# A change to a kernel

A Trainium2 kernel in raw Bass. Each change is traced through the code before it is run; then its result is given, and at the end why.

## The inputs

From the reference program:

~~~python
kernel_name = 'mk_seq_preln_d1_jaxref_r4_85541d'
_drawn_inputs = setup_inputs
def setup_inputs(seed: int=0):
    np.random.seed(seed)
    _w = jnp.asarray
    def _L0_attn_setup():
        import jax, jax.numpy as jnp
        import numpy as np
        B, T, D, H = (64, 128, 256, 256)
        key = jax.random.key(seed)
        k1, k2, k3 = jax.random.split(key, 3)
        scale = 0.02
        return {'x': jax.random.normal(k1, (B, T, D), dtype=jnp.float32), 'Wi': jax.random.normal(k2, (H, D), dtype=jnp.float32) * scale, 'bi': jnp.zeros((H,), dtype=jnp.float32), 'Wh': jax.random.normal(k3, (H, H), dtype=jnp.float32) * scale, 'bh': jnp.zeros((H,), dtype=jnp.float32)}
    _L0_attn_in = _L0_attn_setup()
    def _L0_ffn_setup():
        import jax, jax.numpy as jnp
        import numpy as np
        B, T, D = (4, 512, 256)
        H, DH, E, SEL = (8, 64, 5, 2)
        def _topk_mask(logits, k):
            _, idx = jax.lax.top_k(logits, k)
            return jnp.sum(jax.nn.one_hot(idx, logits.shape[-1], dtype=logits.dtype), axis=-2)
        key = jax.random.key(seed)
        ks = jax.random.split(key, 7)
        s = 0.02
        x = jax.random.normal(ks[0], (B, T, D), dtype=jnp.float32)
        Wq = jax.random.normal(ks[1], (D, H * DH), dtype=jnp.float32) * s
        Wk = jax.random.normal(ks[2], (D, H * DH), dtype=jnp.float32) * s
        Ws = jax.random.normal(ks[3], (D, H * E), dtype=jnp.float32) * s
        Wd = jax.random.normal(ks[4], (D, H * E), dtype=jnp.float32) * s
        Wv = jax.random.normal(ks[5], (E, D, DH), dtype=jnp.float32) * s
        Wo = jax.random.normal(ks[6], (E, DH, D), dtype=jnp.float32) * s
        return {'x': x, 'Wq': Wq, 'Wk': Wk, 'Ws': Ws, 'Wd': Wd, 'Wv': Wv, 'Wo': Wo}
    _L0_ffn_in = _L0_ffn_setup()
    _d = {'L0_attn_x': _L0_attn_in['x'], 'L0_attn_Wi': _L0_attn_in['Wi'], 'L0_attn_bi': _L0_attn_in['bi'], 'L0_attn_Wh': _L0_attn_in['Wh'], 'L0_attn_bh': _L0_attn_in['bh'], 'L0_ffn_Wq': _L0_ffn_in['Wq'], 'L0_ffn_Wk': _L0_ffn_in['Wk'], 'L0_ffn_Ws': _L0_ffn_in['Ws'], 'L0_ffn_Wd': _L0_ffn_in['Wd'], 'L0_ffn_Wv': _L0_ffn_in['Wv'], 'L0_ffn_Wo': _L0_ffn_in['Wo']}
    _x0 = _d['L0_attn_x']
    _d['L0_attn_x'] = jax.random.normal(jax.random.fold_in(jax.random.key(seed), 1), (2, 2048, 256), dtype=_x0.dtype)
    del _x0
    return _d
def setup_inputs(seed=0):
    import zlib
    import numpy as np
    out = dict(_drawn_inputs(seed))
    spreads = {'L0_attn_bi': (0.0, 0.1), 'L0_attn_bh': (0.0, 0.1)}
    factors = {'L0_ffn_Wq': 8.0,
     'L0_ffn_Wk': 8.0,
     'L0_ffn_Ws': 7.448,
     'L0_ffn_Wd': 5.795,
     'L0_ffn_Wv': 2.752,
     'L0_ffn_Wo': 2.773}
    for name, (base, spread) in spreads.items():
        noise = np.random.default_rng([zlib.crc32(name.encode()), seed]).standard_normal(out[name].shape)
        drawn = base * np.exp(spread * noise) if base else spread * noise
        out[name] = jnp.asarray(drawn.astype(out[name].dtype))
    for name, factor in factors.items():
        out[name] = (out[name] * factor).astype(out[name].dtype)
    return out
~~~

## The kernel

This version passes the check below. Parts that the changes do not touch are left out, as marked.

~~~python
from contextlib import ExitStack
import concourse.bass as bass
from concourse import mybir
F32 = mybir.dt.float32
F32R = mybir.dt.float32r
I32 = mybir.dt.int32
ALU = mybir.AluOpType
ACT = mybir.ActivationFunctionType
AX = mybir.AxisListType
RMAX = bass.bass_isa.ReduceOp.max
P = 128
B, T, D = 2, 2048, 256
DC = D // P
H, DH, E, SEL = 8, 64, 5, 2
EPS = 1e-5
C = P // B
L = T // C
WARM = 16
TOLERANCE = 2.0 ** -21
JT = T // P
XV = E * DH
GL = 2 * H * E
PAIRS = H // 2
def build(nc, x, wi_t, wh_t, bi, bh, wq, wk, w_tok, wo, out):
    dram = {
        name: nc.dram_tensor(name, shape, F32, kind="Internal").ap()
# ... lines 27 to 32 left out
    with ExitStack() as ctx:
        ident = ctx.enter_context(nc.sbuf_tensor("ident", [P, P], F32))
        gates = ctx.enter_context(nc.sbuf_tensor("gates", [P, B * JT, 2 * H, E], F32))
        prepare(nc, dram, x, wi_t, wh_t, bi, bh, w_tok, ident, gates)
        attend(nc, dram, wq, wk, wo, ident, gates, out)
def rsqrt(v, link, y, var, tmp, tmp_bits, var_bits, y_bits):
    link(v.tensor_scalar(tmp_bits, var_bits, 1, None, ALU.logical_shift_right))
    link(v.tensor_scalar(y_bits, tmp_bits, -1.0, float(0x5F3759DF), ALU.mult, ALU.add))
    for _ in range(4):
        link(v.tensor_tensor(tmp, y, y, ALU.mult))
        link(v.tensor_tensor(tmp, tmp, var, ALU.mult))
        link(v.tensor_scalar(tmp, tmp, -0.5, 1.5, ALU.mult, ALU.add))
        link(v.tensor_tensor(y, y, tmp, ALU.mult))
def prepare(nc, dram, x, wi_t, wh_t, bi, bh, w_tok, ident, gates):
    with ExitStack() as ctx:
        def sb(name, shape, dt=F32):
            return ctx.enter_context(nc.sbuf_tensor(name, shape, dt))
        def psum(name):
            return ctx.enter_context(nc.psum_tensor(name, [P, 512], F32))
        def sem(name):
            return ctx.enter_context(nc.semaphore(name))
# ... lines 54 to 90 left out
        G = L // 4
        GROUPS = [2, 3, 0, 1]
        PAIR_ORDER = [j for g in GROUPS for j in range(g * G // 2, (g + 1) * G // 2)]
        count = [0]
        def logit_of(t):
            return logit[:, (t % B) * JT + t // B].rearrange("p g e -> p (g e)")
        def link(ins):
            count[0] += 1
            ins.then_inc(dve, 1)
            nc.vector.wait_ge(dve, count[0])
        def statistics(lo, n):
# ... lines 102 to 107 left out
            link(v.tensor_tensor(a, a, a, ALU.mult))
            link(v.tensor_scalar(mean[:, s], mean[:, s], 0.5, None, ALU.mult))
            link(v.tensor_scalar(b2, b2, 1.0 / D, EPS, ALU.mult, ALU.add))
            link(v.scalar_tensor_tensor(var[:, s], a, 0.25, b2, ALU.mult, ALU.add))
            rsqrt(v, link, rstd[:, s], var[:, s], a, a.bitcast(I32), var[:, s].bitcast(I32),
                  rstd[:, s].bitcast(I32))
        with nc.Block() as block:
            @block.sync
            def _(sp):
                for n, g in enumerate(GROUPS):
                    sp.dma_start(x_sb[:, g * G:(g + 1) * G, :], x_rows[:, g * G:(g + 1) * G, :]
                                 ).then_inc(x_in[n], 16)
                    if n == 0:
                        sp.dma_start(wi_sb[:], wi_t.rearrange("(k p) h -> p k h", p=P)).then_inc(w_in, 16)
                        sp.dma_start(wh_sb[:], wh_t.rearrange("(k p) h -> p k h", p=P)).then_inc(w_in, 16)
                        sp.dma_start(bias2[:, 0, :], bi).then_inc(w_in, 16)
                        sp.dma_start(bias2[:, 1, :], bh).then_inc(w_in, 16)
                sp.dma_start(w_tok_sb[:], w_tok.rearrange("(k p) n -> p k n", p=P)).then_inc(w_tok_in, 16)
                for t in range(B * JT):
                    sp.wait_ge(tok_out, t + 1)
                    sp.dma_start(dram["xv_dram"][t % B, t // B], tok_sb[:, t % 2, 0:XV]
                                 ).then_inc(xv_stored[t % 2], 16)
                sp.wait_ge(added, L)
                for b in range(B):
                    sp.dma_start(dram["x1_dram"][b].rearrange("(s c) d -> c s d", c=C),
                                 x_sb[b * C:(b + 1) * C, :, :]).then_inc(stored, 16)
                sp.dma_start(dram["x2t_dram"], x2_t).then_inc(stored, 16)
                sp.wait_ge(stored, 16 * (B + 1))
                for p in range(2):
                    sp.wait_ge(xv_stored[p], 16 * B * JT // 2)
            @block.gpsimd
            def _(pool):
                nc.gpsimd.memset(ident[:], 0.0).then_inc(ident_zero, 1)
                pool.wait_ge(ident_zero, 1)
                nc.gpsimd.affine_select(out=ident[:], in_=ident[:], compare_op=ALU.not_equal, fill=1.0,
                                        base=0, pattern=[[-1, P]], channel_multiplier=1).then_inc(ident_ok, 1)
                pool.wait_ge(mismatch, 1)
                nc.gpsimd.partition_all_reduce(worst[:, 1:2], worst[:, 0:1], P, RMAX).then_inc(reduced, 1)
                for e in range(E):
                    nc.gpsimd.memset(rank[:, :, :, e], float(e)).then_inc(ranks_zero, 1)
                for t in range(B * JT):
                    pool.wait_ge(tok_out, t + 1)
                    nc.gpsimd.tensor_copy(logit_of(t), tok_sb[:, t % 2, XV:XV + GL]
                                          ).then_inc(logits_out, 1)
            @block.vector
            def _(dve_eng):
                v = nc.vector
                link(v.memset(h_t[:, :, 0, :], 0.0))
                def normalise1(half):
                    for n in (2 * half, 2 * half + 1):
                        g = GROUPS[n]
                        dve_eng.wait_ge(x_in[n], 16)
                        for s in range(g * G, (g + 1) * G):
                            link(v.bn_stats(st[:, s, :], x_sb[:, s, :]))
                    lo = GROUPS[2 * half] * G
                    statistics(lo, 2 * G)
                    for s in range(lo, lo + 2 * G):
                        v.tensor_scalar(xn[:, s, :], x_sb[:, s, :], mean[:, s:s + 1], rstd[:, s:s + 1],
                                        ALU.subtract, ALU.mult).then_inc(norm1, 1)
# ... lines 167 to 175 left out
                def start_states(steps):
                    dve_eng.wait_ge(h_ready, 2 * steps)
                    for k in range(DC):
                        last = v.tensor_copy(
                            h_t[:, k, 0, :].rearrange("p (b c) -> p b c", b=B)[:, :, 1:C],
                            h_t[:, k, L, :].rearrange("p (b c) -> p b c", b=B)[:, :, 0:C - 1])
                        last.then_inc(started, 1)
# ... lines 183 to 189 left out
                v.tensor_reduce(worst[:, 0:1], diff[:].rearrange("p k b c -> p (k b c)"), AX.X, ALU.max,
                                apply_absolute_value=True).then_inc(mismatch, 1)
                dve_eng.wait_ge(reduced, 1)
                v.tensor_scalar(flag[:], worst[:, 1:2], TOLERANCE, None, ALU.is_gt).then_inc(flagged, 1)
                dve_eng.wait_ge(flagged, 1)
                again = v.value_load(flag[0:1, 0:1], min_val=0, max_val=1)
# ... lines 196 to 212 left out
                for d in range(1, E):
# ... lines 214 to 216 left out
                    link(v.tensor_tensor(rank[:, :, :, d:E], rank[:, :, :, d:E], gt, ALU.subtract))
                v.tensor_scalar(rank[:], rank[:], SEL - 0.5, None, ALU.is_lt).then_inc(compared, 1)
                dve_eng.wait_ge(compared, 1)
                v.tensor_copy(gates[:, :, H:2 * H, :], rank[:, :, H:2 * H, :])
                sig = logit[:, :, 0:H, :]
                dve_eng.wait_ge(exp_done, 1)
                link(v.tensor_scalar(sig, sig, 1.0, None, ALU.add))
                link(v.reciprocal(sig, sig))
                link(v.tensor_tensor(gates[:, :, 0:H, :], rank[:, :, 0:H, :], sig, ALU.mult))
            @block.tensor
            def _(pe):
                def transpose_pair(n, j, normed, done):
                    for s2 in range(2):
                        for k in range(DC):
                            last = nc.tensor.transpose(
                                normed[n % 2][:, (2 * k + s2) * P:(2 * k + s2 + 1) * P],
                                xn[:, 2 * j + s2, k * P:(k + 1) * P], ident[:])
                    last.then_inc(done, 1)
                def transposes1(lo, hi):
                    for n in range(lo, hi):
                        pe.wait_ge(norm1, 2 * n + 2)
                        if n >= 2 and n - 1 <= L // 4:
                            pe.wait_ge(tp1_act, n - 1)
                        elif n >= 2:
                            pe.wait_ge(tp1_dve, n - 1 - L // 4)
                        transpose_pair(n, PAIR_ORDER[n], tp, tp1)
                def x_part(q, s, alone=False):
                    for m in range(DC):
                        for k in range(DC):
                            last = nc.tensor.matmul(z[q % 2][m][:, 0:P], wi_sb[:, k, m * P:(m + 1) * P],
                                                    xn_t[:, k, s, :], start=(k == 0),
                                                    stop=alone and k == DC - 1)
                        if alone:
                            last.then_inc(z_ready, 1)
                def h_part(parity, steps, slot):
                    for k in range(DC):
                        pe.wait_ge(h_ready, steps * 2 - 1 + k)
                        for m in range(DC):
                            last = nc.tensor.matmul(z[parity][m][:, 0:P], wh_sb[:, k, m * P:(m + 1) * P],
                                                    h_t[:, k, slot, :], start=False, stop=(k == DC - 1))
                            if k == DC - 1:
                                last.then_inc(z_ready, 1)
                def sweep(steps):
                    with pe.Fori(0, L // 2 - 1) as i:
                        h_part(0, i * 2 + steps, i * 2)
                        x_part(1, i * 2 + 1)
                        h_part(1, i * 2 + (steps + 1), i * 2 + 1)
                        x_part(0, i * 2 + 2)
                    h_part(0, steps + (L - 2), L - 2)
                    x_part(1, L - 1)
                    h_part(1, steps + (L - 1), L - 1)
# ... lines 268 to 270 left out
                pe.wait_ge(tp1_act, L // 4)
                x_part(0, L - WARM, alone=True)
                x_part(1, L - WARM + 1)
                with pe.Fori(0, WARM // 2 - 1) as i:
# ... lines 275 to 296 left out
                def back_to_rows(s):
                    if s >= 2:
                        pe.wait_ge(added, s - 1)
                    for k in range(DC):
                        last = nc.tensor.transpose(tp[s % 2][:, k * P:(k + 1) * P], h_t[:, k, s + 1, :],
                                                   ident[:])
                    last.then_inc(back, 1)
# ... lines 304 to 326 left out
            def _(act):
                for n in range(L // 4):
                    act.wait_ge(tp1, n + 1)
                    nc.scalar.activation(xn_t[:, :, 2 * PAIR_ORDER[n]:2 * PAIR_ORDER[n] + 2, :],
                                         tp[n % 2][:].rearrange("p (k s n) -> p k s n", k=DC, s=2),
                                         ACT.Copy).then_inc(tp1_act, 1)
                act.wait_ge(bias_ok, 1)
                def step(parity, steps, slot):
                    for m in range(DC):
                        act.wait_ge(z_ready, steps * 2 + m + 1)
                        nc.scalar.activation(h_t[:, m, slot, :], z[parity][m][:, 0:P], ACT.Tanh,
                                             bias=bias[:, m:m + 1]).then_inc(h_ready, 1)
                with act.Fori(0, WARM // 2) as i:
                    step(0, i * 2, i * 2 + (L - WARM + 1))
                    step(1, i * 2 + 1, i * 2 + (L - WARM + 2))
                with act.Fori(0, L // 2) as i:
                    step(0, i * 2 + WARM, i * 2 + 1)
                    step(1, i * 2 + (WARM + 1), i * 2 + 2)
                act.wait_ge(flagged, 1)
                again = nc.scalar.value_load(flag[0:1, 0:1], min_val=0, max_val=1)
                with act.If(again == 1):
                    with act.Fori(0, C - 1) as r:
                        for s in range(L):
                            step(s % 2, r * L + (WARM + L + s), s + 1)
                for j in range(L // 2):
                    act.wait_ge(tp2, j + 1)
                    for k in range(DC):
                        nc.scalar.activation(
                            x2_t[:, k, :, j * P:(j + 1) * P].rearrange("p b (s c) -> p b s c", s=2),
                            tk[j % 2][:, 2 * k * P:2 * (k + 1) * P].rearrange("p (s b c) -> p b s c", s=2, b=B),
                            ACT.Copy).then_inc(tp2_out, 1)
                    for b in range(B):
                        t = 2 * j + b
                        act.wait_ge(tok, t + 1)
                        if t >= 2:
                            act.wait_ge(logits_out, t - 1)
                            act.wait_ge(xv_stored[t % 2], 16 * (t // 2))
                        nc.scalar.activation(tok_sb[:, t % 2, :], z[0][b][:, 0:XV + GL], ACT.Copy
                                             ).then_inc(tok_out, 1)
                act.wait_ge(compared, 1)
                nc.scalar.activation(logit[:, :, 0:H, :], logit[:, :, 0:H, :], ACT.Exp, scale=-1.0
                                     ).then_inc(exp_done, 1)
SCALE = DH ** -0.5
CH = 512
NCH = T // CH
ROWS = 2 * JT
UNITS = JT // 2
PBUF = 3
LAG_T = 2
LAG_AV = 6
AV_STEPS = JT // 4
HEAD = LAG_AV
FIRST_SLOTS = range(0, HEAD)
OWN_SLOTS = range(HEAD, ROWS)
NEXT_SLOTS = range(ROWS, ROWS + HEAD)
PROJECTED = [(0, True), (1, True), (2, True), (0, False), (1, False), (2, False), (3, False), (3, True)]
PROJ_SLOT = {9: 0, 17: 1, 25: 2}
FIRST_PROJECTED = [(c, q) for q in (False, True) for c in range(NCH)]
LAST_U = UNITS - 2
TURN = ([("e", 0), ("p", 3), ("e", 1), ("p", 4)]
# ... lines 387 to 390 left out
def transposes_in(slot):
    return None if slot < LAG_T or slot in (ROWS, ROWS + 1) else slot - LAG_T
def product_in(slot):
    if slot < HEAD or slot >= ROWS + 4:
        return None, None
    return (UNITS - 1, slot - ROWS) if slot >= ROWS else ((slot - HEAD) // 4, (slot - HEAD) % 4)
def output_in(slot):
    n = slot - LAG_AV - 4
    if slot == ROWS:
        return UNITS - 2
    if slot == ROWS + 4:
        return UNITS - 1
    return n // 4 if 0 <= n and slot < ROWS and n % 4 == 0 else None
def copier(t, g):
    two = t in (ROWS - 2, ROWS - 1) or product_in(t + LAG_T)[0] is None
    return "dve" if g == 1 or (g == 3 and two) else "act"
def buffer_of(r):
    return r % ROWS % PBUF
def former_row(r):
    return max(q for q in range(r) if buffer_of(q) == buffer_of(r))
class Ring:
    def __init__(self, slots, turn=(), projections=(), before=None):
        self.use, self.act, self.dve = {}, {}, {}
        self.before = before.totals() if before else (0, 0, 0)
        for n in projections:
            self.add(("p", n), True, True)
        for slot in slots:
            if slot == ROWS:
                for op in turn:
                    if op[0] == "t":
                        self.add(op, copier(*op[1:]) == "act", copier(*op[1:]) == "dve")
                    elif op[0] == "p":
                        self.add(op, True, True)
            if transposes_in(slot) is not None:
                for g in range(4):
                    who = copier(transposes_in(slot), g)
                    self.add(("t", transposes_in(slot), g), who == "act", who == "dve")
            if slot in PROJ_SLOT:
                self.add(("p", PROJ_SLOT[slot]), True, True)
            if output_in(slot) is not None:
                self.add(("o", output_in(slot)), False, True)
        self.key = {n: key for key, n in self.use.items()}
    def add(self, key, act, dve):
        self.use[key] = len(self.use)
        if act:
            self.act[key] = len(self.act)
        if dve:
            self.dve[key] = len(self.dve)
    def totals(self):
        return len(self.use), len(self.act), len(self.dve)
def attend(nc, dram, wq, wk, wo, ident, gates, out):
    AHEAD = Ring(FIRST_SLOTS, projections=range(2 * NCH))
    BODY = Ring([*OWN_SLOTS, *NEXT_SLOTS], turn=TURN, before=AHEAD)
    A_USE, A_ACT, A_DVE = AHEAD.totals()
    N_USE, N_ACT, N_DVE = BODY.totals()
    assert A_USE % 2 == 0 and N_USE % 2 == 0
    with ExitStack() as ctx:
        def sb(name, shape, dt=F32):
            return ctx.enter_context(nc.sbuf_tensor(name, shape, dt))
        def psum(name, n):
            return ctx.enter_context(nc.psum_tensor(name, [P, n], F32))
        def sem(name):
            return ctx.enter_context(nc.semaphore(name))
        xc = sb("xc", [P, NCH, DC, CH])
        w_pair = sb("w_pair", [P, DC, 2, P])
        q_s = sb("q_s", [P, 2, T], F32R)
        k_s = sb("k_s", [P, 2, 2, T], F32R)
        q_low = sb("q_low", [P, 2, CH], F32R)
        probs = sb("probs", [P, PBUF, T])
        probs_t = sb("probs_t", [P, 2, JT, 2, 2 * P])
# ... lines 461 to 472 left out
        wo_sb = sb("wo_sb", [P, 3, D])
        s_ps = [psum(f"s_ps{c}", 2 * CH) for c in range(2)]
        ring = [psum(f"ring{p}", CH) for p in range(2)]
        av = [psum(f"av{p}", CH) for p in range(2)]
        acc_t = q_low[:].bitcast(F32).rearrange("p a n -> p (a n)")[:, 0:2 * 3 * P].rearrange(
            "p (a c n) -> p a c n", a=2, c=3)
        last = xc[:].rearrange("p c k n -> p (c k n)").rearrange("p (j d) -> p j d", d=D)
        x_in, w_in, wo_in = [sem(f"x_in_{c}") for c in range(NCH)], sem("w_pair_in"), sem("wo_in")
        used, act_out, dve_out = sem("used"), sem("act_out"), sem("dve_out")
        k_in, q_in = [sem(f"k_in{c}") for c in range(NCH // 2)], [sem(f"q_in{c}") for c in range(NCH)]
        scored, s_out, exp_out = sem("scored"), sem("s_out"), sem("exp_out")
        av_done, av_out = sem("av_done"), sem("av_out")
        xv_in, v_mixed, v_in = [sem("xv_in0"), sem("xv_in1")], sem("v_mixed"), sem("v_in")
        dve, pool_chain = sem("dve_chain2"), sem("pool_chain")
        gated, acc_zero = sem("gated"), sem("acc_zero")
        x1_in, projected, finished, out_in = sem("x1_in"), sem("projected"), sem("finished"), sem("out_in")
        class Counts:
            def __init__(self, eng, ring_no, b=None, hp=None):
                self.eng, self.ring, self.b = eng, ring_no, b
                self.p = None if b is None else b * PAIRS + hp
            def wait(self, semaphore, n, per_pair, per_seq=0, before=0):
                v = n + before
                if self.p is not None:
                    v = self.p * per_pair + v
                    if per_seq:
                        v = v + self.b * per_seq
                self.eng.wait_ge(semaphore, v)
            def used(self, key):
                self.wait(used, self.ring.use[key] + 1, N_USE, JT, self.ring.before[0])
            def act_copied(self, key):
                self.wait(act_out, self.ring.act[key] + 1, N_ACT, JT, self.ring.before[1])
            def dve_copied(self, key):
                self.wait(dve_out, self.ring.dve[key] + 1, N_DVE, 0, self.ring.before[2])
            def copied(self, key):
                if key in self.ring.dve:
                    self.dve_copied(key)
                else:
                    self.act_copied(key)
            def row_copied(self, t):
                self.act_copied(("t", t, 2 if copier(t, 3) == "dve" else 3))
                self.dve_copied(("t", t, 3 if copier(t, 3) == "dve" else 1))
        with nc.Block() as block:
            @block.sync
            def _(sp):
                def load_weights(head_pair):
                    for n, w in enumerate((wk, wq)):
                        sp.dma_start(w_pair[:, :, n, :],
                                     w.rearrange("(k p) n -> p k n", p=P)[:, :, bass.ds(head_pair * P, P)]
                                     ).then_inc(w_in, 16)
                def load_chunk(seq, c):
                    sp.dma_start(xc[:, c], dram["x2t_dram"][:, :, bass.ds(seq, 1), c * CH:(c + 1) * CH]
                                 .rearrange("p k o n -> p k (o n)")).then_inc(x_in[c], 16)
                def load_values(seq, n):
                    sp.dma_start(xv_c[:, n % 2],
                                 dram["xv_dram"][bass.ds(seq, 1), 2 * n:2 * n + 2]
                                 .rearrange("o j p (e k) -> p (o j) e k", e=E)).then_inc(xv_in[n % 2], 16)
                def other_halves(projection):
                    c, is_query = projection
                    top, bottom = slice(0, DH), slice(DH, P)
                    if is_query:
                        cs = slice(c * CH, (c + 1) * CH)
                        for h, to, of in ((0, bottom, top), (1, top, bottom)):
                            sp.dma_start(q_s[to, h, cs].bitcast(F32), q_low[of, c % 2, :].bitcast(F32)
                                         ).then_inc(q_in[c], 16)
                    elif c % 2:
                        cs = slice((c - 1) * CH, (c + 1) * CH)
                        for h, to, of in ((0, bottom, top), (1, top, bottom)):
                            sp.dma_start(k_s[to, :, h, cs].bitcast(F32), k_s[of, :, h, cs].bitcast(F32)
                                         ).then_inc(k_in[c // 2], 16)
                load_weights(0)
                load_chunk(0, 0)
                for n in range(2):
                    load_values(0, n)
                for c in range(1, NCH):
                    load_chunk(0, c)
                sp.dma_start(wo_sb[:, 0:2, :], wo[0:2 * P].rearrange("(c p) d -> p c d", p=P)).then_inc(wo_in, 16)
                sp.dma_start(wo_sb[0:DH, 2, :], wo[2 * P:XV]).then_inc(wo_in, 16)
                for n in range(2, UNITS):
                    for m in range(*((0, 4) if n == 2 else (n + 1, n + 2) if n < 7 else (0, 0))):
                        sp.wait_ge(dve_out, m + 1)
                        other_halves(FIRST_PROJECTED[m])
                    sp.wait_ge(v_mixed, n - 1)
                    load_values(0, n)
                sp.wait_ge(v_mixed, UNITS)
                sp.dma_start(v_sb[:], v_next[:]).then_inc(v_in, 16)
                with sp.Fori(0, B) as b:
                    with sp.Fori(0, PAIRS) as hp:
                        c = Counts(sp, BODY, b, hp)
                        following = (b * PAIRS + hp + 1) % (B * PAIRS)
                        seq, pair = sp.snap(following // PAIRS), sp.snap(following % PAIRS)
                        for n in range(UNITS):
                            c.wait(v_mixed, n - 1, UNITS, 0, UNITS)
                            load_values(seq, n)
                            if n == 1:
                                load_weights(pair)
                                for chunk in range(NCH):
                                    load_chunk(seq, chunk)
                            if n in (4, 6, 7):
                                m = {4: 0, 6: 1, 7: 2}[n]
                                c.dve_copied(("p", m))
                                other_halves(PROJECTED[m])
                        for m in range(3, 2 * NCH):
                            c.dve_copied(("p", m))
                            other_halves(PROJECTED[m])
                        c.wait(v_mixed, UNITS, UNITS, 0, UNITS)
                        c.wait(av_done, UNITS, UNITS)
                        sp.dma_start(v_sb[:], v_next[:]).then_inc(v_in, 16)
                    for n in range(2):
                        sp.dma_start(last[:, 8 * n:8 * n + 8, :],
                                     dram["x1_dram"][bass.ds(b, 1), n * T // 2:(n + 1) * T // 2]
                                     .rearrange("o (j p) d -> p (o j) d", p=P)).then_inc(x1_in, 16)
                    rows = out.rearrange("b (c s) d -> b s c d", s=L)[bass.ds(b, 1)]
                    for j in range(JT):
                        sp.wait_ge(finished, b * JT + (j + 1))
                        for s2 in range(2):
                            sp.dma_start(rows[0, 2 * j + s2], last[s2 * C:(s2 + 1) * C, j, :]).then_inc(out_in, 16)
                    sp.wait_ge(out_in, b * (32 * JT) + 32 * JT)
            @block.gpsimd
            def _(pool):
                g = nc.gpsimd
                def weigh(n, link):
                    for h in range(2):
                        g_w = gate_v[:, 2 * n:2 * n + 2, h, :].unsqueeze(3).to_broadcast([P, 2, E, DH])
                        link(g.tensor_tensor(mixed[:], xv_c[:, n % 2], g_w, ALU.mult))
                        to = v_next[:, 2 * n:2 * n + 2, h, :]
                        for e in range(1, E):
                            left = mixed[:, :, 0, :] if e == 1 else to
                            ins = g.tensor_tensor(to, left, mixed[:, :, e, :], ALU.add)
                            if h == 0 or e < E - 1:
                                link(ins)
                    ins.then_inc(v_mixed, 1)
                def mix(u, link):
                    for i in range(2):
                        j = 2 * u + i
                        link(g.tensor_tensor(mixed[:], o_rows[:, u % 2, i].unsqueeze(2).to_broadcast([P, 2, E, DH]),
                                             gate_o[:, j].unsqueeze(3).to_broadcast([P, 2, E, DH]), ALU.mult))
                        link(g.tensor_tensor(acc[:, j], acc[:, j], mixed[:, 0], ALU.add))
                        ins = g.tensor_tensor(acc[:, j], acc[:, j], mixed[:, 1], ALU.add)
                        if i == 0:
                            link(ins)
                    ins.then_inc(gated, 1)
                total = [0]
                def link0(ins):
                    total[0] += 1
                    ins.then_inc(pool_chain, 1)
                    pool.wait_ge(pool_chain, total[0])
                g.memset(mixed[:], 0.0).then_inc(gated, 2)
                pool.wait_ge(gated, 2)
                link0(g.tensor_copy(gate_v[:], gates[:, 0:JT, 0:2, :]))
                for n in range(UNITS):
                    pool.wait_ge(xv_in[n % 2], 16 * (n // 2 + 1))
                    weigh(n, link0)
                    pool.wait_ge(v_mixed, n + 1)
                before = total[0]
                LINKS = 2 + 9 * UNITS + 5 * UNITS
                with pool.Fori(0, B) as b:
                    with pool.Fori(0, PAIRS) as hp:
                        c = Counts(pool, BODY, b, hp)
                        following = (b * PAIRS + hp + 1) % (B * PAIRS)
                        seq, pair = pool.snap(following // PAIRS), pool.snap(following % PAIRS)
                        done = [0]
                        def link(ins):
                            done[0] += 1
                            ins.then_inc(pool_chain, 1)
                            c.wait(pool_chain, done[0], LINKS, 0, before)
                        link(g.tensor_copy(gate_o[:], gates[:, bass.ds(b * JT, JT),
                                                            bass.ds(hp * 2 + H, 2), :]))
                        link(g.tensor_copy(gate_v[:], gates[:, bass.ds(seq * JT, JT),
                                                            bass.ds(pair * 2, 2), :]))
                        c.wait(v_in, 16, 16)
                        for n in range(UNITS + 2):
                            if n < UNITS:
                                c.wait(xv_in[n % 2], 16 * (n // 2 + 1), 16 * UNITS // 2, 0, 16 * UNITS // 2)
                                weigh(n, link)
                                c.wait(v_mixed, n + 1, UNITS, 0, UNITS)
                            if n >= 2:
                                u = n - 2
                                if u == 0:
                                    pool.wait_ge(acc_zero, b + 1)
                                c.dve_copied(("o", u))
                                mix(u, link)
                                c.wait(gated, u + 1, UNITS, 0, 2)
                        assert done[0] == LINKS
            @block.vector
            def _(eng):
                v = nc.vector
                def low_parts(projection, src):
                    c, is_query = projection
                    cs = slice(c * CH, (c + 1) * CH)
                    for h in range(2):
                        ps = slice(h * DH, (h + 1) * DH)
                        upper = q_s[ps, h, cs] if is_query else k_s[ps, 0, h, cs]
                        to = q_low[ps, c % 2, :] if is_query else k_s[ps, 1, h, cs]
                        ins = v.tensor_tensor(to, src[ps, :], upper.bitcast(F32), ALU.subtract)
                    ins.then_inc(dve_out, 1)
                def scores_out(c, r, c2):
                    c.wait(scored, 2 * r + c2 + 1, 2 * ROWS)
                    if c2 == 0 and r >= PBUF and ("t", former_row(r), 3) in c.ring.use:
                        c.used(("t", former_row(r), 3))
                    if c2 == 1:
                        c.wait(s_out, 2 * r + 1, 2 * ROWS)
                    v.tensor_scalar(probs[:, buffer_of(r), c2 * T // 2:(c2 + 1) * T // 2], s_ps[c2][:],
                                    -SCALE, least[:, r % ROWS, 0:1] if c2 else None, ALU.mult, ALU.min,
                                    accum_out=least[:, r % ROWS, c2:c2 + 1]).then_inc(s_out, 1)
                def transposed_out(c, t, g):
                    c.used(("t", t, g))
                    u = t // 4
                    if u >= 2:
                        c.wait(av_done, u - 1, UNITS)
                    v.tensor_copy(probs_t[:, u % 2, 4 * g:4 * g + 4, t % 2, (t // 2 % 2) * P:(t // 2 % 2 + 1) * P],
                                  ring[c.ring.use["t", t, g] % 2][:].rearrange("p (j n) -> p j n", n=P)
                                  ).then_inc(dve_out, 1)
                def projection_out(c, n):
                    c.act_copied(("p", n))
                    chunk, is_query = PROJECTED[n]
                    if is_query:
                        c.wait(q_in[(chunk - 2) % NCH], 64 if chunk >= 2 else 32, 32)
                    low_parts(PROJECTED[n], ring[c.ring.use["p", n] % 2])
                def rows_out(c, u):
# ... lines 692 to 700 left out
                                    ring[c.ring.use["o", u] % 2][:, 0:2 * P].rearrange("p (n d) -> p n d", d=DH),
                                    inv[:].unsqueeze(2).to_broadcast([P, 4, DH]), ALU.mult
                                    ).then_inc(dve_out, 1)
                def turn(c):
                    for op in TURN:
                        if op[0] == "p":
                            projection_out(c, op[1])
                        elif op[0] == "t" and copier(*op[1:]) == "dve":
                            transposed_out(c, *op[1:])
                def one_slot(c, slot):
                    t = transposes_in(slot)
                    scores_out(c, slot, 0)
                    if t is not None:
                        transposed_out(c, t, 1)
                    scores_out(c, slot, 1)
                    if t is not None and copier(t, 3) == "dve":
                        transposed_out(c, t, 3)
                    if slot in PROJ_SLOT:
                        projection_out(c, PROJ_SLOT[slot])
                    if output_in(slot) is not None:
                        rows_out(c, output_in(slot))
                c = Counts(eng, AHEAD)
                for n in range(2 * NCH):
                    eng.wait_ge(act_out, n + 1)
                    if n >= NCH + 2:
                        eng.wait_ge(q_in[n - NCH - 2], 32)
                    low_parts(FIRST_PROJECTED[n], ring[n % 2])
                for slot in FIRST_SLOTS:
                    one_slot(c, slot)
                with eng.Fori(0, B) as b:
                    eng.wait_ge(used, b * (PAIRS * N_USE + JT) + A_USE)
                    v.memset(acc[:], 0.0).then_inc(acc_zero, 1)
                    with eng.Fori(0, PAIRS) as hp:
                        c = Counts(eng, BODY, b, hp)
                        for slot in OWN_SLOTS:
                            one_slot(c, slot)
                        turn(c)
                        for slot in NEXT_SLOTS:
                            one_slot(c, slot)
                    eng.wait_ge(x1_in, b * 32 + 32)
                    for j in range(JT):
                        eng.wait_ge(projected, b * JT + (j + 1))
                        v.tensor_tensor(last[:, j, :], av[j % 2][:, 0:D], last[:, j, :], ALU.add
                                        ).then_inc(finished, 1)
            @block.tensor
            def _(pe):
                mm = nc.tensor.matmul
                def project(projection, bank):
                    c, is_query = projection
                    for k in range(DC):
                        ins = mm(bank[:], w_pair[:, k, int(is_query), :], xc[:, c, k, :], start=(k == 0),
                                 stop=(k == DC - 1))
                    ins.then_inc(used, 1)
                def bank_of(c, key):
                    n = c.ring.use[key]
                    if n >= 2:
                        c.copied(c.ring.key[n - 2])
                    elif n == 0:
                        c.wait(act_out, 0, N_ACT, JT, A_ACT)
                        c.wait(dve_out, -1, N_DVE, 0, A_DVE)
                    else:
                        c.wait(dve_out, 0, N_DVE, 0, A_DVE)
                    return ring[n % 2]
                def scores(c, r, c2):
                    h, i = r % 2, r % ROWS // 2
                    pairs = 1 + r // ROWS
                    if r % 8 == 0 and c2 == 0:
                        c.wait(q_in[r % ROWS // 8], 32 * pairs, 32)
                    if r >= 1:
                        c.wait(s_out, 2 * (r - 1) + c2 + 1, 2 * ROWS)
                    if r % ROWS == 0:
                        c.wait(k_in[c2], 32 * pairs, 32)
                    for part in range(2):
                        for n in range(2 * c2, 2 * c2 + 2):
                            ins = mm(s_ps[c2][:, (n % 2) * CH:(n % 2 + 1) * CH], q_s[:, h, i * P:(i + 1) * P],
                                     k_s[:, part, h, n * CH:(n + 1) * CH], start=(part == 0), stop=(part == 1))
                    ins.then_inc(scored, 1)
                def transposes(c, t, g):
                    to = bank_of(c, ("t", t, g))
                    c.wait(exp_out, t + 1, ROWS)
                    for n in range(4):
                        ins = nc.tensor.transpose(to[:, n * P:(n + 1) * P],
                                                  probs[:, buffer_of(t), (4 * g + n) * P:(4 * g + n + 1) * P],
                                                  ident[:])
                    ins.then_inc(used, 1)
                def product(c, u, part, half):
                    if part == 0 and half == 0:
                        if u == 0:
                            c.wait(act_out, 0, N_ACT, JT, A_ACT)
                            c.wait(dve_out, 0, N_DVE, 0, A_DVE)
                            c.wait(v_in, 16, 16)
                        else:
                            c.row_copied(4 * u + 3)
                        if u >= 2:
                            c.wait(av_out, u - 1, UNITS)
                    for j in range(part * AV_STEPS + half * 2, part * AV_STEPS + half * 2 + 2):
                        for h in range(2):
                            ins = mm(av[u % 2][h * DH:(h + 1) * DH, 0:2 * P], v_sb[:, j, h, :],
                                     probs_t[:, u % 2, j, h, :], start=(j == 0), stop=(j == JT - 1))
                    if part == 3 and half == 1:
                        ins.then_inc(av_done, 1)
                def projection(c, n):
                    bank = bank_of(c, ("p", n))
                    if n == 0:
                        c.wait(w_in, 64, 32)
                    c.wait(x_in[PROJECTED[n][0]], 32, 16)
                    project(PROJECTED[n], bank)
                def output(c, u):
                    bank = bank_of(c, ("o", u))
                    c.wait(av_out, u + 1, UNITS)
                    for i in range(2):
                        ins = nc.tensor.transpose(bank[:, i * P:(i + 1) * P],
                                                  o_t[:, u % 2, i * P:(i + 1) * P], ident[:])
                    ins.then_inc(used, 1)
                def turn(c):
                    for op in TURN:
                        if op[0] == "p":
                            projection(c, op[1])
                        elif op[0] == "t":
                            transposes(c, *op[1:])
                        elif op[0] == "av":
                            product(c, LAST_U, *op[1:])
                def one_slot(c, slot):
                    t = transposes_in(slot)
                    u, part = product_in(slot)
                    scores(c, slot, 0)
                    if t is not None:
                        transposes(c, t, 0)
                    if u is not None:
                        product(c, u, part, 0)
                    if t is not None:
                        transposes(c, t, 1)
                    scores(c, slot, 1)
                    if t is not None:
                        transposes(c, t, 2)
                    if u is not None:
                        product(c, u, part, 1)
                    if t is not None:
                        transposes(c, t, 3)
                    if slot in PROJ_SLOT:
                        projection(c, PROJ_SLOT[slot])
                    if output_in(slot) is not None:
                        output(c, output_in(slot))
                pe.wait_ge(w_in, 32)
                for n in range(2 * NCH):
                    if n < NCH:
                        pe.wait_ge(x_in[n], 16)
                    if n >= 2:
                        pe.wait_ge(dve_out, n - 1)
                    project(FIRST_PROJECTED[n], ring[n % 2])
                c = Counts(pe, AHEAD)
                for slot in FIRST_SLOTS:
                    one_slot(c, slot)
                with pe.Fori(0, B) as b:
                    with pe.Fori(0, PAIRS) as hp:
                        c = Counts(pe, BODY, b, hp)
                        for slot in OWN_SLOTS:
                            one_slot(c, slot)
                        turn(c)
                        for slot in NEXT_SLOTS:
                            one_slot(c, slot)
                    pe.wait_ge(wo_in, 32)
                    pe.wait_ge(dve_out, b * (PAIRS * N_DVE) + (PAIRS * N_DVE + A_DVE))
                    pe.wait_ge(act_out, b * (PAIRS * N_ACT + JT) + (PAIRS * N_ACT + A_ACT))
                    for j in range(JT + 1):
                        if j < JT:
                            pe.wait_ge(gated, b * (PAIRS * UNITS) + ((PAIRS - 1) * UNITS + 2 + j // 2 + 1))
                            if j >= 2:
                                pe.wait_ge(act_out, b * (PAIRS * N_ACT + JT) + (PAIRS * N_ACT + A_ACT + j - 1))
                            a = acc[:, j].rearrange("p e d -> p (e d)")
                            for k in range(3):
                                w = P if k < 2 else DH
                                ins = nc.tensor.transpose(ring[j % 2][0:w, k * P:(k + 1) * P],
                                                          a[:, k * P:k * P + w], ident[:])
                            ins.then_inc(used, 1)
                        if j >= 1:
                            i = j - 1
                            pe.wait_ge(act_out, b * (PAIRS * N_ACT + JT) + (PAIRS * N_ACT + A_ACT + i + 1))
                            if i >= 2:
                                pe.wait_ge(finished, b * JT + (i - 1))
                            for k in range(3):
                                w = P if k < 2 else DH
                                ins = mm(av[i % 2][:, 0:D], acc_t[0:w, i % 2, k, :], wo_sb[0:w, k, :],
                                         start=(k == 0), stop=(k == 2))
                            ins.then_inc(projected, 1)
                    pe.wait_ge(finished, b * JT + JT)
            @block.scalar
            def _(act):
                a = nc.scalar.activation
                def upper_parts(projection, src):
                    c, is_query = projection
                    cs = slice(c * CH, (c + 1) * CH)
                    for h in range(2):
                        ps = slice(h * DH, (h + 1) * DH)
                        ins = a(q_s[ps, h, cs] if is_query else k_s[ps, 0, h, cs], src[ps, :], ACT.Copy)
                    ins.then_inc(act_out, 1)
                def exponentials(c, r, half):
                    if half == 0:
                        c.wait(s_out, 2 * r + 2, 2 * ROWS)
                    x = probs[:, buffer_of(r), half * T // 2:(half + 1) * T // 2]
                    ins = a(x, x, ACT.Exp, bias=least[:, r % ROWS, 1:2], scale=-1.0,
                            accum_out=sums[:, r % ROWS, half:half + 1])
                    if half:
                        ins.then_inc(exp_out, 1)
                def transposed_out(c, t, g):
                    c.used(("t", t, g))
                    u = t // 4
                    if u >= 2:
                        c.wait(av_done, u - 1, UNITS)
                    a(probs_t[:, u % 2, 4 * g:4 * g + 4, t % 2, (t // 2 % 2) * P:(t // 2 % 2 + 1) * P],
                      ring[c.ring.use["t", t, g] % 2][:].rearrange("p (j n) -> p j n", n=P), ACT.Copy
                      ).then_inc(act_out, 1)
                def projection_out(c, n):
                    c.used(("p", n))
                    upper_parts(PROJECTED[n], ring[c.ring.use["p", n] % 2])
                def turn(c):
                    for op in TURN:
                        if op[0] == "e":
                            exponentials(c, ROWS - 1, op[1])
                        elif op[0] == "p":
                            projection_out(c, op[1])
                        elif op[0] == "t" and copier(*op[1:]) == "act":
                            transposed_out(c, *op[1:])
                def one_slot(c, slot):
                    r, t = slot - 1, transposes_in(slot)
                    new_row = slot not in (0, ROWS)
                    if new_row:
                        exponentials(c, r, 0)
                    if t is not None:
                        transposed_out(c, t, 0)
                    if new_row:
                        exponentials(c, r, 1)
                    if output_in(slot) is not None:
                        u = output_in(slot)
                        c.wait(av_done, u + 1, UNITS)
                        if u >= 2:
                            c.used(("o", u - 2))
                        a(o_t[:, u % 2, :], av[u % 2][:, 0:2 * P], ACT.Copy).then_inc(av_out, 1)
                    if t is not None:
                        transposed_out(c, t, 2)
                        if copier(t, 3) == "act":
                            transposed_out(c, t, 3)
                    if slot in PROJ_SLOT:
                        projection_out(c, PROJ_SLOT[slot])
                for n in range(2 * NCH):
                    act.wait_ge(used, n + 1)
                    upper_parts(FIRST_PROJECTED[n], ring[n % 2])
                c = Counts(act, AHEAD)
                for slot in FIRST_SLOTS:
                    one_slot(c, slot)
                with act.Fori(0, B) as b:
                    with act.Fori(0, PAIRS) as hp:
                        c = Counts(act, BODY, b, hp)
                        for slot in OWN_SLOTS:
                            one_slot(c, slot)
                        turn(c)
                        for slot in NEXT_SLOTS:
                            one_slot(c, slot)
                    for n in (NCH - 2, NCH - 1):
                        act.wait_ge(q_in[n], b * (32 * PAIRS) + 32 * (PAIRS + 1))
                    for j in range(JT):
# ... lines 962 to 966 left out
_INS = ["x", "wi_t", "wh_t", "bi", "bh", "wq", "wk", "w_tok", "wo"]
def kernel(L0_attn_x, L0_attn_Wi, L0_attn_bi, L0_attn_Wh, L0_attn_bh, L0_ffn_Wq, L0_ffn_Wk, L0_ffn_Ws,
# ... lines 969 to 984 left out
    arrays = {k: np.ascontiguousarray(v) for k, v in arrays.items()}
    nc = bacc.Bacc("TRN2", target_bir_lowering=False, num_devices=1, dynamic_dma_scratch_size=1024)
    args = [nc.dram_tensor(k, arrays[k].shape, mybir.dt.from_np(arrays[k].dtype), kind="ExternalInput").ap()
            for k in _INS]
    out = nc.dram_tensor("out", [B, T, D], F32, kind="ExternalOutput").ap()
# ... lines 990 to 993 left out
~~~

## The check

Each version is built for the chip and then run in the instruction-level simulator with its race detector on. The run must end, and the outputs must be finite and agree with the reference within bounds. A version can fail by a data race, a semaphore race, a deadlock, NaN or inf, wrong values, a read of memory that it has not written, or a refusal by the build. The simulator fills memory that was never written with NaN and refuses most reads of bytes that still belong to an earlier tile.

## Change 1, to the kernel above

~~~diff
--- before.py
+++ after.py
@@ -565,13 +565,14 @@
                             load_values(seq, n)
                             if n == 1:
                                 load_weights(pair)
+                                sp.wait_ge(out_in, b * (32 * JT))
                                 for chunk in range(NCH):
                                     load_chunk(seq, chunk)
                             if n in (4, 6, 7):
                                 m = {4: 0, 6: 1, 7: 2}[n]
                                 c.dve_copied(("p", m))
                                 other_halves(PROJECTED[m])
-                        for m in range(3, 2 * NCH):
+                        for m in (4, 6, 7):
                             c.dve_copied(("p", m))
                             other_halves(PROJECTED[m])
                         c.wait(v_mixed, UNITS, UNITS, 0, UNITS)
@@ -586,7 +587,6 @@
                         sp.wait_ge(finished, b * JT + (j + 1))
                         for s2 in range(2):
                             sp.dma_start(rows[0, 2 * j + s2], last[s2 * C:(s2 + 1) * C, j, :]).then_inc(out_in, 16)
-                    sp.wait_ge(out_in, b * (32 * JT) + 32 * JT)
             @block.gpsimd
             def _(pool):
                 g = nc.gpsimd
@@ -770,10 +770,11 @@
                         c.wait(s_out, 2 * (r - 1) + c2 + 1, 2 * ROWS)
                     if r % ROWS == 0:
                         c.wait(k_in[c2], 32 * pairs, 32)
-                    for part in range(2):
-                        for n in range(2 * c2, 2 * c2 + 2):
-                            ins = mm(s_ps[c2][:, (n % 2) * CH:(n % 2 + 1) * CH], q_s[:, h, i * P:(i + 1) * P],
-                                     k_s[:, part, h, n * CH:(n + 1) * CH], start=(part == 0), stop=(part == 1))
+                    for n in range(2 * c2, 2 * c2 + 2):
+                        to = s_ps[c2][:, (n % 2) * CH:(n % 2 + 1) * CH]
+                        q = q_s[:, h, i * P:(i + 1) * P]
+                        mm(to, q, k_s[:, 0, h, n * CH:(n + 1) * CH], start=True, stop=False)
+                        ins = mm(to, q, k_s[:, 1, h, n * CH:(n + 1) * CH], start=False, stop=True)
                     ins.then_inc(scored, 1)
                 def transposes(c, t, g):
                     to = bank_of(c, ("t", t, g))
@@ -789,6 +790,8 @@
                             c.wait(act_out, 0, N_ACT, JT, A_ACT)
                             c.wait(dve_out, 0, N_DVE, 0, A_DVE)
                             c.wait(v_in, 16, 16)
+                            if c.b is not None:
+                                c.eng.wait_ge(finished, c.b * JT)
                         else:
                             c.row_copied(4 * u + 3)
                         if u >= 2:
@@ -883,7 +886,6 @@
                                 ins = mm(av[i % 2][:, 0:D], acc_t[0:w, i % 2, k, :], wo_sb[0:w, k, :],
                                          start=(k == 0), stop=(k == 2))
                             ins.then_inc(projected, 1)
-                    pe.wait_ge(finished, b * JT + JT)
             @block.scalar
             def _(act):
                 a = nc.scalar.activation
~~~

### Trace

1. Hunks, in the diff's order.
 - Sync, body: `sp.wait_ge(out_in, b * (32 * JT))` is added at `n == 1`, ahead of the `load_chunk` calls. It touches `xc`, which `last` aliases, and `out_in`.
 - Sync: the tail loop over `m` shrinks from 3..7 to `(4, 6, 7)`. It touches `dve_out` waits and `other_halves`.
 - Sync, end of each sequence: the wait for `out_in` at `b * 512 + 512` is removed.
 - Tensor `scores`: the loop order over `part` and `n` is exchanged. It touches `s_ps`, `q_s`, `k_s`, `scored`.
 - Tensor `product`: a wait on `finished` at `c.b * JT` is added for `u == 0`.
 - Tensor, end of each sequence: the wait for `finished` at `b * JT + JT` is removed.

2. Can `xc` be reloaded while output stores still read `last`? `last = xc[:].rearrange(...)` shares the bytes. JT = T // P = 16, so 32 stores of 16 each give `out_in` 512 per sequence. For b=0, hp=0..3 the new wait is for 0. After b=0, SP issues 32 stores and goes on. At b=1, hp=0, n=0 only `load_values` runs, into `xv_c`. At n=1 `load_weights` fills `w_pair`, no alias of `last`. Then `out_in >= 512` stands before the first `load_chunk`.
 The Trainium skill's page on DMA warns that in-flight DMAs sharing a semaphore can meet a partial count. Here 512 is the sum of every increment issued so far, and the next `out_in` store is issued only after hp=3 of b=1. So 512 means that all 32 have landed. For hp=1..3 of b=1 the threshold stays 512 and is already met. The added wait closes the reload.

3. Does the x1 load into `last` at the end of b=1 have another unordered neighbour? It follows, on SP, the 512 wait of b=1, so b=0's stores are done. Against projections that read `xc`, SP has waited `c.wait(av_done, UNITS, UNITS)`. The last product (u=7) sits in slots 32..35, after `turn(c)` on the tensor queue, and matmuls complete in program order. So all eight projections have read `xc`. This is independent of the shrunken loop.

4. Does dropping m=3 and m=5 lose a copy? `PROJECTED[3]` is (0, False) and `PROJECTED[5]` is (2, False). In `other_halves`, a key projection acts only under `elif c % 2`; chunks 0 and 2 issue nothing. m=4 is (1, False), m=6 is (3, False), m=7 is (3, True), and all still issue.
 Only the waits are lost. The DMA for m=4 moves `k_s` chunks 0 and 1, so it needs p3's vector write too. `TURN` shows `("p", 3)` before `("p", 4)`, and `Ring.add` numbers `dve` in that order, so reaching p4's count includes p3. The same holds for p5 under p6 if `TURN` lists p5 first; those lines are left out. The upper halves by the scalar engine come first, as `projection_out` begins with `c.act_copied`. On the printed lines nothing is lost.

5. The last `out_in` wait: for b=0, step 2 replaces it. For b=1 nothing waits for the final 32 stores. Is there a later access? `attend` is the last call in the printed `build`, and no printed line touches `last` or `out` afterwards. The stores were issued after `sp.wait_ge(finished, b * JT + (j + 1))`, so their data is complete. Whether the run's end covers outstanding DMAs is not stated by the Trainium skill; an ended run with undelivered stores would leave wrong output. No printed line reuses the memory or clears `out_in`, so no race is visible. This stays as a small open risk.

6. Is `scores` still a correct accumulation? `s_ps[c2]` is [128, 1024] fp32, 4096 bytes, two banks; each `to` is 512 columns, one bank. For c2=0: n=0 writes bank 0 with `start=True` then `start=False`, then n=1 does bank 1. For c2=1, n=2 and 3 likewise. The Trainium skill's PSUM page says `first_mm` clears written bits over the whole 2 KiB bank; each group has its own bank and now closes before the next opens. The sum per element has the same two terms in the same order.
 `ins` is the last matmul, n=2*c2+1, part 1; matmuls complete in program order, so `scored` still covers all four. Operands and types are the former ones. `k_in[c2]` at `r % ROWS == 0` precedes all reads of both parts, and covers chunks 2*c2 and 2*c2+1. Closed.

7. Removed tensor wait: which resources did `finished >= b*16+16` guard? First the `av` banks, which the vector engine reads in `v.tensor_tensor(last[:, j, :], av[j % 2][:, 0:D], ...)`. Tail matmuls i=14 and 15 may still be unread when PE enters b=1. The first BODY slots are 6, 7, ...; `product_in(6)` is (0, 0). AHEAD slots 0..5 give `(None, None)`. So the first `av` write of b=1 is `product(c, 0, 0, 0)`, writing `av[0]`. It meets part 0, half 0, u 0 and now waits `finished >= 16`. That covers the readers of `av[0]` and `av[1]`, so u=1 is covered as well. For b=0 the threshold is 0; for hp=1..3 it is already met. `c.b` is the `Fori` variable and `c.eng` is `pe`. Closed by the added line.

8. What else can PE now overtake in slot 6, before that product? `scores(c, 6, 0)` writes `s_ps[0]`, guarded by `s_out` for row 5, emitted by the vector engine in slots 32..37 of the pair before. `transposes(c, 4, 0)` writes `ring[0]`. Its `bank_of` has n == 0 and waits `act_out` with `JT` added per sequence. At p=4, b=1 that is 4*N_ACT + 16 + A_ACT, which includes all scalar copies of the tail. PE itself has already waited to i=15 for the same count. `ring[1]` is therefore free too. The vector engine meanwhile reads only `av`, and `s_ps`, `ring` and `av` take 4 + 2 + 2 = 8 separate banks, so no collision arises.

9. `acc_t` aliases `q_low`. Could b=1's `low_parts` overwrite it under a tail matmul? The vector engine reaches `low_parts` only after waiting `projected` at b*16+16, that is, after the last matmul read. The clearing of `acc` waits on `used`, with the same JT per sequence. Neither rested on the removed wait.

10. New cycles? PE in b=1 slot 6 needs `finished` 16. The vector tail needs `x1_in` and `projected`; PE has issued all `projected` before leaving the tail. SP's `x1_in` loads need `av_done` and `v_mixed` of pair 3, both earlier. The stores need `finished` only. SP's 512 wait precedes the `x_in` that PE needs in slot 9: `x_in` must reach 32 + 4*16 = 96, and the loads before it give 16*6 = 96. Nothing before it waits for slot 9. No cycle.

11. Weighing. No race, deadlock or numerical change was found. The riskiest new access is the b=1 product into `av[0]` while the vector tail may still read; `c.eng.wait_ge(finished, c.b * JT)` closes it. The reload of `xc` is closed by the `out_in` wait. The residue is the final unwaited stores and the unseen order of p5 and p6 in `TURN`. The forecast is a pass.

Verdict before the run: it passes the check (chance of passing: 90 in 100).

### Result

The version failed with a semaphore race.

~~~text
SemaphoreRace: The program ends on core 0 but no engine of the core is ordered after these semaphore increments. Wait for each on core 0 before the program ends (a plain Pool drain also waits for Pool's own DMAs):
  semaphore $165 out_in: SP (I-3012) (incremented it to 528), SP (I-3017) (incremented it to 544), SP (I-3025) (incremented it to 560), 28 more, and last SP (I-3212) (incremented it to 1024)
~~~

## Trying a fix

Step 5 left this open: for b=1 nothing waits for the final 32 stores. The message's `out_in` increments 528 to 1024 are those stores, 3 + 28 + 1 of 16 each above 512. SP issues them, so SP must wait for 1024 after its `b` loop.

~~~diff
--- before.py
+++ after.py
@@ -588,4 +588,5 @@
                         for s2 in range(2):
                             sp.dma_start(rows[0, 2 * j + s2], last[s2 * C:(s2 + 1) * C, j, :]).then_inc(out_in, 16)
+                sp.wait_ge(out_in, B * 32 * JT)
             @block.gpsimd
             def _(pool):
~~~

B * 32 * JT is 2 * 32 * 16 = 1024, exactly the sum of all `out_in` increments, so the wait is reachable and covers every store. It stands outside both loops, so the deferred wait for 512 keeps its place. The stores depend only on `finished`, which does not depend on this wait, so no cycle arises. A second fault hidden by the end-of-program report is possible but unlikely: steps 2, 7 and 10 hold. Chance of passing: 95 in 100.

The patched version passed the check.

The run confirms that a reachable wait for all of `out_in` clears the report; the patched version was not run on a chip. The sentence above that SP must wait is too strict: the message asks only that some engine of the core be ordered after these increments, and SP is one choice. The patch cures the fault: SP now waits for the second sequence's stores before it ends, an order the failing version lacked. It gives up no part of the change, since the first sequence's stores may still overlap the next pair's start. The run tested all hunks together, so it proves none of them alone.

## Why change 1 failed

The deciding rule comes from the check's own message: an engine of the core must be ordered after every semaphore increment by a DMA before the program ends. Before the change, the wait for `out_in` at the end of each trip of the `b` loop met this rule, for the last trip as well.

For a chip, the Trainium skill's DMA page says that only the full semaphore increment shows that the data has landed. Whether the end of a program would cover stores in flight is left open here, and harm on a chip was not run.

The trace in hindsight. Step 5 reached the place and counted it correctly but went wrong in closing it. To find that "no race is visible", it looked only for a later access or a clear of `out_in`, and left "a small open risk". It assumed that a semaphore race needs a second user; increments that no wait covers before the end were enough. Step 11 then stated falsely that no race was found, named the product into `av[0]` as the riskiest access, and forecast a pass.

The printed code showed it: the removed line was the only `out_in` wait that reached the final count, and the new one stops at `b * (32 * JT)` for the last b.

The deciding steps 2, 7 and 10 hold. The open order of p5 and p6 in step 4 lies in left-out lines; the shrunken loop over `m` also stands in the patched version, which passed.

To carry over. When a wait at the end of a loop body is moved to the start of the next trip, count the increments of the last trip against the highest value any wait still reaches. In this check, a DMA's semaphore increments that no engine of the core is ordered after when the program ends are a semaphore race even if nothing reuses the memory.
